# A change to a kernel

A Trainium2 kernel in raw Bass. Each change is traced through the code before it is run; then its result is given, and at the end why.

## The inputs

From the reference program:

~~~python
kernel_name = 'mk_gnn_ffn_d2_gnn_r32_11a4a8'
~~~

The reference program's inputs, by name, type and shape:

~~~text
x: float32 [256, 512]
src: int32 [8448]
dst: int32 [8448]
edge_type_4: int32 [8448]
edge_weight: float32 [8448]
L0_gnn_W: float32 [512, 512]
L0_gnn_b: float32 [512]
L0_gnn_diffusion_weights: float32 [4]
L0_ffn_ln1_g: float32 [512]
L0_ffn_ln1_b: float32 [512]
L0_ffn_Wq: float32 [512, 512]
L0_ffn_bq: float32 [512]
L0_ffn_Wk: float32 [512, 512]
L0_ffn_bk: float32 [512]
L0_ffn_Wv: float32 [512, 512]
L0_ffn_bv: float32 [512]
L0_ffn_Wo: float32 [512, 512]
L0_ffn_bo: float32 [512]
L0_ffn_gate_W: float32 [512, 8]
L0_ffn_gate_b: float32 [8]
L0_ffn_W1: float32 [8, 512, 2048]
L0_ffn_b1: float32 [8, 2048]
L0_ffn_W2: float32 [8, 2048, 512]
L0_ffn_b2: float32 [8, 512]
L1_gnn_W_self: float32 [512, 512]
L1_gnn_b_self: float32 [512]
L1_gnn_W_rel: float32 [4, 512, 512]
L1_gnn_b_rel: float32 [4, 512]
L1_gnn_ln1_g: float32 [512]
L1_gnn_ln1_b: float32 [512]
L1_gnn_ln2_g: float32 [512]
L1_gnn_ln2_b: float32 [512]
L1_gnn_W_ffn1: float32 [512, 1024]
L1_gnn_b_ffn1: float32 [1024]
L1_gnn_W_ffn2: float32 [1024, 512]
L1_gnn_b_ffn2: float32 [512]
L1_ffn_W: float32 [7, 160, 160]
L1_ffn_b: float32 [7, 160]
~~~

## The kernel

This version passes the check below. Parts that the changes do not touch are left out, as marked.

~~~python
from contextlib import ExitStack
import numpy as np
import concourse.bass as bass
from concourse import mybir
ALU = mybir.AluOpType
ACT = mybir.ActivationFunctionType
F32 = mybir.dt.float32
BF16 = mybir.dt.bfloat16
F16 = mybir.dt.float16
I32 = mybir.dt.int32
AX_X = mybir.AxisListType.X
ds = bass.ds
P = 128
N = 256
D = 512
NT = N // P
KD = D // P
H, HD = 8, 64
NE, FF = 8, 2048
NF = FF // P
R = 4
F2 = 2 * D
NF2 = F2 // P
EDGES = 8448
CH = EDGES // P
GC = 3
NG = CH // GC
GX = NE - 2
GPE = 3
EARLY = NG - GX * GPE
WD = 32
NW = N // WD
UNROLL = 11
# ... lines 34 to 40 stand in the diff
ROUND = 12582912.0
SLOT = 4096
V_BQ, V_BK, V_BF1, V_GA, V_GB = 0, 4, 8, 16, 22
NV = 28
# ... lines 45 to 48 left out
def build(nc, a):
    with ExitStack() as ctx:
        def sb(name, shape, dt=F32):
            return ctx.enter_context(nc.sbuf_tensor(name, shape, dt))
        def sem(name):
            return ctx.enter_context(nc.semaphore(name))
        ps = ctx.enter_context(nc.psum_tensor("ps", [P, 8, 512], F32))
# ... lines 56 to 60 left out
        rel = sb("rel", [P, NT, N * R])
        iota = sb("iota", [P, N * R], F16)
        ident = sb("ident", [P, P])
        ones = sb("ones", [P, P])
        onesb = sb("onesb", [P, P], BF16)
        trib = sb("trib", [P, P], BF16)
        rowsA = sb("rowsA", [P, 4, D])
        misc = sb("misc", [P, NM])
        vec = sb("vec", [P, NV])
        ebias = sb("ebias", [P, 2, NF + KD])
        Q0 = 32
        brow = sb("brow", [Q0 + R + 1, D])
        srow = sb("srow", [Q0 + R + 1, N])
        b0row, biasR = brow[0:1, :], brow[Q0:Q0 + R + 1, :]
        rrow, rsum5 = srow[0:1, :], srow[Q0:Q0 + R + 1, :]
        edge_w = sb("edge_w", [P, CH])
        srcf = sb("srcf", [P, CH])
        dstf = sb("dstf", [P, CH])
        span = sb("span", [CH, 2])
        winf = sb("winf", [1, 4, NG])
        key = sb("key", [P, CH])
        gatew = sb("gatew", [P, KD, NE])
        desc8 = sb("desc8", [P, NE])
# ... lines 84 to 93 left out
        g8 = sb("g8", [P, 4, NT, NE])
        picks = sb("picks", [P, NT, 2, NE], BF16)
        cnt = sb("cnt", [1, 2 * NE], I32)
# ... lines 97 to 103 left out
        def view(base, at, shape, dt=None):
            n = int(np.prod(shape))
            v = base[:, at:at + n]
            if len(shape) == 2:
                v = v.rearrange("p (a b) -> p a b", a=shape[0])
            elif len(shape) == 3:
                v = v.rearrange("p (a b c) -> p a b c", a=shape[0], b=shape[1])
# ... lines 111 to 116 left out
        B, S, A, M1, Q = (view(s7, i * 512, (NT, N)) for i in range(5))
# ... lines 118 to 120 left out
        onehot = s6[:, 1024:1024 + UNROLL * N].bitcast(BF16).rearrange("p (s a n) -> p s a n", s=UNROLL, a=2)
# ... lines 122 to 125 left out
        perm = view(pre, free, (NT, N))
        permT = view(pre, free + 512, (NT, N))
        rowsAf = rowsA[:].rearrange("p a n -> p (a n)")
        srcoh = [view(rowsAf, b * GC * N, (GC, N)) for b in range(2)]
# ... lines 130 to 135 stand in the diff
        sorted_rows = view(pre, 0, (NT, D))
        Wrel = ring[:, 0:2, :].rearrange("p s n -> p (s n)").rearrange("p (r k n) -> p r k n", r=R, k=KD)
        Wself = view(ring[:, 2, :], 0, (KD, D))
        rowsB = view(ring[:, 2, :], KD * D, (4, D))
# ... lines 140 to 142 left out
        GWA = view(ring[:, 5, :], 0, (GL, GE))
        GWB = view(ring[:, 5, :], GL * GE, (GL, GE))
        GW0 = ring[0:3, 5, 2 * GL * GE:2 * GL * GE + GE]
        UT = view(pre, 0, (KD, R, N))
        hT = view(pre, NF * N, (NF2, N))
        ghA = pre[:, NF * N + NF2 * N:NF * N + NF2 * N + 4 * N].rearrange("p (l q n) -> p l q n", l=2, q=2)
        ghB = pre[:, NF * N + NF2 * N + 4 * N:NF * N + NF2 * N + 8 * N].rearrange("p (l q n) -> p l q n", l=2, q=2)
        h0T = pre[0:3, NF * N + NF2 * N + 8 * N:NF * N + NF2 * N + 10 * N]
        outrow = view(pre, NF * N, (NT, D))
        x_in, edge_in, w0_in, small_in, rows_in, gate_in = map(sem, ("x_in", "edge_in", "w0_in", "small_in", "rows_in", "gate_in"))
        qkvo_in = [sem(f"w{c}_in") for c in "qkvo"]
        slot_in = [sem(f"slot{j}_in") for j in range(8)]
        half_done = sem("half_done")
        ebias_in = [sem(f"ebias{s}_in") for s in range(2)]
# ... lines 157 to 162 stand in the diff
        act_step = sem("act_step")
        ln_var, ln_rstd = sem("ln_var"), sem("ln_rstd")
        adj_built, adj_used = sem("adj_built"), sem("adj_used")
        b_ready, bt_done, a_ready, m1_done, m1_ready, m2_done, q2_ready, h_out, h_row, h_scaled, l0_done = map(sem, (
            "b_ready", "bt_done", "a_ready", "m1_done", "m1_ready", "m2_done", "q2_ready", "h_out", "h_row", "h_scaled",
# ... lines 168 to 170 left out
        zeroed = sem("zeroed")
        rel_cleared = sem("rel_cleared")
        xn_ready = sem("xn_ready")
# ... lines 174 to 179 left out
        sort_ready_act = sem("sort_ready_act")
        o_done, gate_done, gate_max, gate_exp, route_ready, cum_done, cnt_ready, perm_ready = map(
            sem, ("o_done", "gate_done", "gate_max", "gate_exp", "route_ready", "cum_done", "cnt_ready", "perm_ready"))
        sort_done, sort_ready, permt_done, permt_ready = map(sem, ("sort_done", "sort_ready", "permt_done", "permt_ready"))
# ... lines 184 to 186 left out
        dstt_done, span_ready, spant_done, win_ready = map(sem, ("dstt_done", "span_ready", "spant_done", "win_ready"))
        group_built, group_done, group_added = map(sem, ("group_built", "group_done", "group_added"))
# ... lines 189 to 194 left out
        layer_done = [sem(f"layer_tile{t}_done") for t in range(NT)]
        units_ready = [sem(f"units_tile{t}_ready") for t in range(NT)]
# ... lines 197 to 201 left out
                run(WIDTHS[0])
            with eng.Else():
                run(WIDTHS[1])
        block = ctx.enter_context(nc.Block())
# ... lines 206 to 212 stand in the diff
            sp.dma_start(gatew[:], a["gate_W"].rearrange("(k p) n -> p k n", p=P)).then_inc(gate_in, 16)
            def load_slot(i, j):
                sp.dma_start(ring[:, j, :], a["experts"][ds(2 * i + j // 4, 1), j % 4].rearrange("a p n -> p (a n)"))\
                    .then_inc(slot_in[j], 16)
            def load_bias(i, s):
                sp.dma_start(ebias[:, s, :], a["expert_b"][ds(2 * i + s, 1)].rearrange("a p n -> p (a n)"))\
# ... lines 219 to 223 left out
            sp.wait_ge(ort_done, 2)
            load_slot(0, 6)
            sp.wait_ge(group_done, EARLY)
            load_slot(0, 7)
            with sp.Fori(1, NE // 2) as i:
                for s in range(2):
                    before = 2 * i + s - 2
                    for half in range(2):
                        sp.wait_ge(h_done, before * NF + NF // 2 * (half + 1))
                        load_slot(i, 4 * s + half)
                    sp.wait_ge(half_done, before + 1)
                    load_slot(i, 4 * s + 2)
                    sp.wait_ge(e2_done, before + 2)
                    load_slot(i, 4 * s + 3)
                    sp.wait_ge(outs_ready, before + 2)
                    load_bias(i, s)
            sp.wait_ge(h_done, (NE - 1) * NF)
            sp.dma_start(Wrel, a["W_rel"].rearrange("r (k p) n -> p r k n", p=P)).then_inc(wrel_in, 16)
            sp.wait_ge(half_done, NE - 1)
            sp.dma_start(Wself, a["W_self"].rearrange("(k p) n -> p k n", p=P)).then_inc(wself_in, 16)
            sp.dma_start(rowsB, a["rowsB"][0:4, :].partition_broadcast(P)).then_inc(rowsb_in, 16)
            sp.wait_ge(e2_done, NE)
            sp.dma_start(Wf1, a["W_f1"].rearrange("(k p) n -> p k n", p=P)).then_inc(wf1_in, 16)
            sp.wait_ge(h_done, NE * NF - NF // 2)
            sp.dma_start(Wf2, a["W_f2"].rearrange("(k p) n -> p k n", p=P)).then_inc(wf2_in, 16)
            sp.wait_ge(h_done, NE * NF)
            sp.dma_start(GWA, a["GW"].rearrange("l p n -> p l n")).then_inc(gw_in, 16)
            sp.dma_start(GWB, a["GWB"].rearrange("l p n -> p l n")).then_inc(gw_in, 16)
            sp.dma_start(GW0, a["GW0"]).then_inc(gw_in, 16)
            sp.dma_start(rowF2, a["rowsB"][4, :].partition_broadcast(P)).then_inc(rowsb_in, 16)
            sp.wait_ge(out_ready, 1)
            sp.dma_start(a["out"].rearrange("(t p) d -> p t d", p=P), outrow).then_inc(out_done, 16)
            sp.wait_ge(out_done, 16)
        @block.gpsimd
        def _(pool):
# ... lines 259 to 262 left out
            nc.gpsimd.tensor_scalar(ln0[:, 0, :], ln0[:, 3, :], -1.0 / D, None, ALU.mult).then_inc(mean0, 1)
            pool.wait_ge(sq0, 1)
            pool.wait_ge(consts, 1)
            nc.gpsimd.tensor_scalar(ln0[:, 1, :], ln0[:, 4, :], 1.0 / D, EPS, ALU.mult, ALU.add).then_inc(pool_step, 1)
# ... lines 267 to 270 left out
            nc.gpsimd.tensor_tensor(ln0[:, 5, :], ln0[:, 2, :], ln0[:, 0, :], ALU.mult).then_inc(rstd0, 1)
# ... lines 272 to 275 left out
            nc.gpsimd.memset(ones[:], 1.0).then_inc(consts, 1)
            nc.gpsimd.memset(onesb[:], 1.0).then_inc(consts, 1)
# ... lines 278 to 286 left out
            for t in range(NT):
                nc.gpsimd.memset(rel[:, t, :], 0.0).then_inc(group_added, 1)
            pool.wait_ge(consts, 8)
            pool.wait_ge(group_added, NT)
# ... lines 291 to 293 left out
            for n in range(NT * 6):
                if n == NT:
                    pool.wait_ge(k_done, 1)
                    nc.gpsimd.memset(sortT[:, :, N:2 * N], 0.0).then_inc(zeroed, 1)
# ... lines 298 to 302 left out
                nc.gpsimd.tensor_scalar(vpe[:, t:t + 1], mv[:, t, 1:2], EPS, None, ALU.add).then_inc(pool_step, 1)
# ... lines 304 to 307 left out
        def _(act):
            act.dma_start(x[:], a["x"].rearrange("(t p) d -> p t d", p=P)).then_inc(x_in, 16)
            act.dma_start(vec[:], a["vec"]).then_inc(small_in, 16)
            act.dma_start(b0row, a["b0"]).then_inc(small_in, 16)
# ... lines 312 to 333 left out
            for t in range(NT):
                act.wait_ge(h_out, t + 1)
# ... lines 336 to 346 left out
            for j in range(KD):
                ins = nc.scalar.activation(kT[:, j, :], ps[:, 2 + j // 2, (j % 2) * N:(j % 2 + 1) * N], ACT.Identity,
                                           bias=vec[:, V_BK + j:V_BK + j + 1])
            ins.then_inc(k_ready, 1)
            def exponentials(h):
# ... lines 352 to 354 left out
                for t in range(NT):
                    ins = nc.scalar.activation(prob[:, h % 3, t, :], ps[:, h % 3, t * N:(t + 1) * N], ACT.Exp,
                                               bias=sm[:, h % 3, t:t + 1], accum_out=attsum[:, t, h:h + 1])
# ... lines 358 to 374 left out
            for t in range(NT):
                ins = nc.scalar.activation(g8[:, 1, t, :], g8[:, 0, t, :], ACT.Exp, bias=sm[:, 5, t:t + 1],
# ... lines 377 to 380 left out
            nc.scalar.activation(sortT[:, 2:4, 0:N], ps[:, 3, :].rearrange("p (k n) -> p k n", k=2), ACT.Copy)\
                .then_inc(sort_ready_act, 1)
            act.wait_ge(cnt_ready, 1)
            with act.Fori(0, NE // 2) as i:
                for s in range(2):
                    e = 2 * i + s
                    n = act.value_load(cnt[0:1, ds(NE + e, 1)], min_val=0, max_val=N)
                    def gelus(w):
                        act.wait_ge(ebias_in[s], 16 * i + 16)
                        act.wait_ge(e2_done, e + 1)
                        for f in range(NF):
                            act.wait_ge(h_done, e * NF + f + 1)
                            nc.scalar.activation(hidT[:, f, 0:w], ps[:, f % HB, 0:w], ACT.Gelu_apprx_tanh,
                                                 bias=ebias[:, s, f:f + 1]).then_inc(hid_ready, 1)
# ... lines 395 to 401 left out
            for n in range(NT * NF2):
                t, f = divmod(n, NF2)
                if n == NF2 - 2:
                    columns(xnT, 0, 1, xt_done, NT * 3 + 2, xt_ready)
                act.wait_ge(f1_done, n + 1)
                nc.scalar.activation(hT[:, f, t * P:(t + 1) * P], ps[:, 4 + n % 4, 0:P], ACT.Gelu,
# ... lines 408 to 419 stand in the diff
            def adj_chunk(c, s, **flags):
                pe.wait_ge(adj_built, c + 1)
                for t in range(NT):
                    ins = mm(ps[:, t, 0:N], onehot[:, s, 0, t * P:(t + 1) * P], onehot[:, s, 1, :], **flags)
                ins.then_inc(adj_used, 1)
            def transposes(bank, src, t, ready, count, done):
                pe.wait_ge(ready, count)
                for k in range(KD):
                    ins = nc.tensor.transpose(ps[:, bank + t, k * P:(k + 1) * P], src[:, t, k * P:(k + 1) * P], ident[:])
                ins.then_inc(done, 1)
# ... lines 430 to 439 stand in the diff
            pe.wait_ge(consts, CONSTS)
            pe.wait_ge(xn0_ready, 1)
            for k in range(KD):
                for t in range(NT):
                    at = (k % 2) * N + t * P
                    ins = nc.tensor.transpose(ps[:, 2 + k // 2, at:at + P], xn[:, t, k * P:(k + 1) * P], ident[:])
            ins.then_inc(xt0_done, 1)
            adj_turn(3 * UNROLL)
# ... lines 448 to 462 stand in the diff
                    for m in range(NT):
                        ins = mm(ps[:, bank, t * N:(t + 1) * N], A[:, m, t * P:(t + 1) * P], src[:, m, :],
                                 start=m == 0, stop=m == NT - 1)
# ... lines 466 to 468 left out
            for t in range(NT):
                for k in range(NT):
                    ins = mm(ps[:, 2 + t, :], Q[:, k, t * P:(t + 1) * P], hR[:, k, :], start=k == 0, stop=k == NT - 1)
                ins.then_inc(l0_done, 1)
            pe.wait_ge(dstf_ready, 1)
            nc.tensor.transpose(ps[0:CH, 6, 0:P], dstf[:], ident[:]).then_inc(dstt_done, 1)
            def project_columns(w, bank, at, size):
                for j in range(KD):
                    for k in range(KD):
                        to = (j % 2) * N + at
                        ins = mm(ps[:, bank + j // 2, to:to + size], w[:, k, j * P:(j + 1) * P],
                                 xnT[:, k, at:at + size], start=k == 0, stop=k == KD - 1)
                return ins
            for n, (w, bank, done) in enumerate(((Wq, 4, q_done), (Wk, 2, k_done))):
                pe.wait_ge(qkvo_in[n], 16)
                if n == 0:
                    for t in range(NT):
                        transposes(0, xn, t, xn_ready, t + 1, xt_done)
                        pe.wait_ge(xt_ready, t + 1)
                        ins = project_columns(w, bank, t * P, P)
                else:
                    ins = project_columns(w, bank, 0, N)
                ins.then_inc(done, 1)
                if n == 0:
                    pe.wait_ge(span_ready, 1)
                    for m in range(2):
                        ins = nc.tensor.transpose(ps[0:1, 7, m * CH:(m + 1) * CH], span[:, m:m + 1], ident[0:CH, 0:CH])
                    ins.then_inc(spant_done, 1)
            def values(t):
                for k in range(KD):
                    ins = mm(ps[:, 6 + t, :], xnT[:, k, t * P:(t + 1) * P], Wv[:, k, :], start=k == 0, stop=k == KD - 1)
                ins.then_inc(v_done, 1)
            def scores(h):
# ... lines 502 to 504 left out
                for t in range(NT):
                    ins = mm(ps[:, h % 3, t * N:(t + 1) * N], qT[p0:p0 + HD, j, t * P:(t + 1) * P], kT[p0:p0 + HD, j, :],
                             start=True, stop=True)
                ins.then_inc(score_done, 1)
            def weighted(h):
                pe.wait_ge(probt_ready[h % 2], h // 2 + 1)
                for t in range(NT):
                    for u in range(NT):
                        ins = mm(ps[:, 6 + t, h * HD:(h + 1) * HD], probT[:, h % 2, u, t * P:(t + 1) * P],
# ... lines 514 to 521 left out
            pe.wait_ge(win_ready, 1)
# ... lines 523 to 542 left out
            for t in range(NT):
                pe.wait_ge(ot_ready, t + 1)
                for k in range(KD):
                    ins = mm(ps[:, 4 + t, :], oT[:, k, t * P:(t + 1) * P], Wo[:, k, :], start=k == 0, stop=k == KD - 1)
                ins.then_inc(o_done, 1)
            def group_window(out, sources, weights):
                for t in range(NT):
                    for c in range(GC):
                        ins = mm(out[:, t * WD * R:(t + 1) * WD * R], sources[:, c, t * P:(t + 1) * P],
                                 weights[:, c, :], start=c == 0, stop=c == GC - 1)
# ... lines 553 to 560 stand in the diff
            early_group(1)
            for t in range(NT):
                if t == 1:
                    transposes(2, xn, t, xn_ready, NT + 2, xt_done)
                pe.wait_ge(xt_ready, NT + t + 1)
                for k in range(KD):
# ... lines 567 to 584 stand in the diff
                    ins = mm(ps[:, 2 + j // 2, (j % 2) * N:(j % 2 + 1) * N], xn[:, k, j * P:(j + 1) * P], perm[:, k, :],
                             start=k == 0, stop=k == NT - 1)
# ... lines 587 to 597 stand in the diff
                pe.wait_ge(group_added, n + 1)
                group_window(ps[:, HB + b, :], srcoh[b], relrhs[b]).then_inc(group_done, 1)
            def hidden(i, s, e, off, w, groups):
# ... lines 601 to 606 stand in the diff
                        pe.wait_ge(hid_ready, e * NF + f - HB + 1)
                    w1 = ring[:, q, :].rearrange("p (k n) -> p k n", k=KD)
                    for k in range(KD):
                        ins = mm(ps[:, f % HB, 0:w], w1[:, k, fi * P:(fi + 1) * P], sortT[:, k, ds(off, w)],
# ... lines 611 to 614 left out
            def output(i, s, e, w):
                for f in range(NF):
# ... lines 617 to 624 left out
                    for j in range(KD):
                        ins = mm(ps[:, 4 + j, 0:w], w2[:, fi, j * P:(j + 1) * P], hidT[:, f, 0:w],
# ... lines 627 to 631 left out
            def expert(i, s, groups, between=None):
                e = 2 * i + s
                off = pe.value_load(cnt[0:1, ds(e, 1)], min_val=0, max_val=N)
                n = pe.value_load(cnt[0:1, ds(NE + e, 1)], min_val=0, max_val=N)
# ... lines 636 to 639 left out
            def degrees():
                for c in range(2):
                    for t in range(NT):
                        ins = mm(ps[:, HB + c, :], ones[:], rel[:, t, c * 512:(c + 1) * 512], start=t == 0, stop=t == NT - 1)
                ins.then_inc(deg_done, 1)
            with pe.Fori(0, GX // 2) as i:
# ... lines 646 to 648 left out
            with pe.If(wide > 0):
                with pe.Fori(0, NG) as g:
                    with pe.Fori(0, NW) as w:
                        pe.wait_ge(srcoh_built, g + 1)
                        pe.wait_ge(relrhs_built, g * NW + w + 1)
                        group_window(ps[:, HB, :], srcoh[0], relrhs[0]).then_inc(win_done, 1)
                pe.wait_ge(win_added, NG * NW)
            with pe.Else():
                pe.wait_ge(group_added, NG + NT)
# ... lines 658 to 666 left out
            pe.wait_ge(outs_ready, NE + 1)
# ... lines 668 to 683 left out
            for u in range(NT):
                pe.wait_ge(xn_ready, NT * 2 + u + 1)
# ... lines 686 to 732 left out
            def features(t):
                pe.wait_ge(feat_ready, t + 1)
                for q in range(2):
                    at = t * N + q * P
                    ins = nc.tensor.transpose(ps[0:3, 4, at:at + P], feat[:, q, t, :], ident[:])
                ins.then_inc(feat_done, 1)
            def layer(l, t):
                if l == 0:
                    pe.wait_ge(h0_ready, t + 1)
                    mm(ps[:, 2 * t, 0:N], GW0[:, 0:GA], h0T[:, t * N:(t + 1) * N], start=True, stop=True)
                    mm(ps[0:GB, 2 * t + 1, 0:N], GW0[:, GA:GE], h0T[:, t * N:(t + 1) * N], start=True, stop=True)\
                        .then_inc(layer_done[t], 1)
                    return
                pe.wait_ge(units_ready[t], 2 * l)
                hA, hB = ghA[:, (l - 1) % 2, t, :], ghB[:, (l - 1) % 2, t, :]
                if l < GL - 1:
                    mm(ps[:, 2 * t, 0:N], GWA[:, l, 0:GA], hA, start=True, stop=False)
                    mm(ps[:, 2 * t, 0:N], GWB[:, l, 0:GA], hB, start=False, stop=True)
                    mm(ps[0:GB, 2 * t + 1, 0:N], GWA[:, l, GA:GE], hA, start=True, stop=False)
                    mm(ps[0:GB, 2 * t + 1, 0:N], GWB[:, l, GA:GE], hB, start=False, stop=True).then_inc(layer_done[t], 1)
                else:
                    for q in range(2):
                        o = ps[:, 5, q * NT + t:q * NT + t + 1]
                        mm(o, hA[:, q * P:(q + 1) * P], GWA[:, l, RESULT:RESULT + 1], start=True, stop=False)
                        ins = mm(o, hB[:, q * P:(q + 1) * P], GWB[:, l, RESULT:RESULT + 1], start=False, stop=True)
# ... lines 758 to 760 left out
            for l in range(GL + LAG):
                if l < GL:
                    layer(l, 0)
                if l == LAG:
                    features(1)
                if l >= LAG:
                    layer(l - LAG, 1)
        @block.vector
        def _(dve):
            V = nc.vector
            steps = [0]
            def link(ins):
                steps[0] += 1
                ins.then_inc(dve_step, 1)
                dve.wait_ge(dve_step, steps[0])
            norms = [0]
            def measure(src, t):
                link(V.bn_stats(stats[:, t, :], src[:, t, :]))
# ... lines 779 to 785 stand in the diff
                measure(xn, t)
                dve.wait_ge(ln_var, norms[0])
# ... lines 788 to 813 stand in the diff
                diag = S[:, t, t * P:(t + 1) * P]
                ins = V.tensor_tensor(diag, diag, ident[:], ALU.add)
            link(ins)
            link(V.tensor_reduce(sm[:, 8, :], S, AX_X, ALU.add))
            link(V.tensor_scalar(sm[:, 8, :], sm[:, 8, :], 1.0, None, ALU.max))
            link(V.reciprocal(sm[:, 9, :], sm[:, 8, :]))
            for t in range(NT):
                ins = V.tensor_scalar(A[:, t, :], S[:, t, :], sm[:, 9, t:t + 1], None, ALU.mult)
            ins.then_inc(a_ready, 1)
            dve.wait_ge(rows_in, 32)
            link(V.tensor_scalar(Q, S, misc[:, M_DW + 1:M_DW + 2], None, ALU.mult))
            dve.wait_ge(m1_done, 1)
            V.tensor_copy(M1, ps[:, 7, :].rearrange("p (t n) -> p t n", t=NT)).then_inc(m1_ready, 1)
            dve.wait_ge(m1_ready, 1)
            link(V.scalar_tensor_tensor(Q, M1, misc[:, M_DW + 2:M_DW + 3], Q, ALU.mult, ALU.add))
            dve.wait_ge(m2_done, 1)
# ... lines 830 to 841 stand in the diff
            dve.wait_ge(xn_ready, NT)
            dve.wait_ge(xt_done, 2)
            link(V.tensor_tensor(xn[:], xn[:], rowsA[:, RA_BO, :].unsqueeze(1).broadcast_to([P, NT, D]), ALU.add))
            dve.wait_ge(small_in, 48)
            dve.wait_ge(q_done, 1)
            for j in range(KD):
                ins = V.tensor_scalar(qT[:, j, :], ps[:, 4 + j // 2, (j % 2) * N:(j % 2 + 1) * N],
                                      vec[:, V_BQ + j:V_BQ + j + 1], HD ** -0.5, ALU.add, ALU.mult)
            ins.then_inc(q_ready, 1)
            dve.wait_ge(spant_done, 1)
            for m, op in enumerate((ALU.min, ALU.max)):
                link(V.tensor_reduce(winf[:, m, :], ps[0:1, 7, m * CH:(m + 1) * CH].rearrange("p (g c) -> p g c", c=GC), AX_X, op))
            link(V.tensor_scalar(winf[:, 0, :], winf[:, 0, :], float(N - WD), None, ALU.min))
            link(V.tensor_tensor(winf[:, 2, :], winf[:, 1, :], winf[:, 0, :], ALU.subtract))
            link(V.tensor_reduce(winf[:, 3, 0:1], winf[:, 2, :], AX_X, ALU.max))
            V.tensor_scalar(win[:, 0:NG], winf[:, 0, :], float(R), None, ALU.mult)
            V.tensor_scalar(win[:, NG:], winf[:, 3, 0:1], float(WD), None, ALU.is_ge).then_inc(win_ready, 1)
            dve.wait_ge(win_ready, 1)
# ... lines 860 to 863 left out
            def weights(out, first, col):
                for c in range(GC):
                    ins = V.tensor_scalar(out[:, c, :], iota[:, ds(col, WD * R)], key[:, ds(first + c, 1)],
                                          edge_w[:, ds(first + c, 1)], ALU.is_equal, ALU.mult)
                return ins
            def add_window(bank, col, at=0):
                part = rel[:, :, ds(col, WD * R)]
# ... lines 871 to 876 stand in the diff
                weights(early_relrhs[g], g * GC, early_windows[g]).then_inc(group_built, 1)
            def row_max(h):
                dve.wait_ge(score_done, h + 1)
                link(V.tensor_reduce(sm[:, 4, :], ps[:, h % 3, :].rearrange("p (t n) -> p t n", t=NT), AX_X, ALU.max))
                V.tensor_scalar(sm[:, h % 3, :], sm[:, 4, :], -1.0, None, ALU.mult).then_inc(neg_max, 1)
# ... lines 882 to 885 left out
            V.tensor_tensor(vR, ps[:, 6:8, :], rowsA[:, RA_BV, :].unsqueeze(1).broadcast_to([P, NT, D]), ALU.add).then_inc(v_ready, 1)
# ... lines 887 to 897 left out
            for t in range(NT):
                V.tensor_tensor(oR[:, t, :].rearrange("p (h d) -> p h d", h=H), ps[:, 6 + t, :].rearrange("p (h d) -> p h d", h=H),
                                attsum[:, t, :].unsqueeze(2).broadcast_to([P, H, HD]), ALU.mult).then_inc(or_ready, 1)
            for t in range(NT):
                dve.wait_ge(o_done, t + 1)
                link(V.tensor_tensor(xn[:, t, :], ps[:, 4 + t, :], xn[:, t, :], ALU.add))
                normalise_affine(xn, t, rowsA[:, RA_G, :], rowsA[:, RA_B, :]).then_inc(xn_ready, 1)
            dve.wait_ge(gate_done, 1)
            link(V.tensor_tensor(g8[:, 0], ps[:, 4, 0:NT * NE].rearrange("p (t e) -> p t e", t=NT),
                                 misc[:, M_GATE:M_GATE + NE].unsqueeze(1).broadcast_to([P, NT, NE]), ALU.add))
            link(V.tensor_reduce(sm[:, 4, :], g8[:, 0], AX_X, ALU.max))
            V.tensor_scalar(sm[:, 5, :], sm[:, 4, :], -1.0, None, ALU.mult).then_inc(gate_max, 1)
            dve.wait_ge(gate_exp, 1)
            link(V.reciprocal(sm[:, 10, :], sm[:, 6, :]))
            def per_token(m):
                return sm[:, m, :].unsqueeze(2).broadcast_to([P, NT, NE])
            experts8 = desc8[:].unsqueeze(1).broadcast_to([P, NT, NE])
            link(V.tensor_tensor(g8[:, 1], g8[:, 1], per_token(10), ALU.mult))
            link(V.tensor_reduce(sm[:, 7, :], g8[:, 1], AX_X, ALU.max))
            link(V.tensor_tensor(g8[:, 2], g8[:, 1], per_token(7), ALU.is_ge))
            link(V.tensor_tensor(g8[:, 2], g8[:, 2], experts8, ALU.mult))
            link(V.tensor_reduce(sm[:, 11, :], g8[:, 2], AX_X, ALU.max))
            V.tensor_tensor(picks[:, :, 0, :], experts8, per_token(11), ALU.is_lt)
            ins = V.tensor_tensor(picks[:, :, 1, :], experts8, per_token(11), ALU.is_equal)
# ... lines 922 to 924 left out
            V.tensor_copy(cnt[:], ps[0:1, 5, NT * NE:(NT + 2) * NE]).then_inc(cnt_ready, 1)
            link(V.tensor_tensor(g8[:, 3], picks[:, :, 1, :], ps[:, 5, 0:NT * NE].rearrange("p (t e) -> p t e", t=NT), ALU.mult))
            link(V.tensor_reduce(sm[:, 9, :], g8[:, 3], AX_X, ALU.add))
            for t in range(NT):
                ins = V.tensor_scalar(perm[:, t, :], iota[:, 0:N], sm[:, 9, t:t + 1], None, ALU.is_equal)
            ins.then_inc(perm_ready, 1)
# ... lines 931 to 937 stand in the diff
                e = 2 * i + s
                def build(m):
                    n, b = EARLY + e * GPE + m, (s * GPE + m) % 2
                    sources(srcoh[b], n * GC)
                    weights(relrhs[b], n * GC, window(n)).then_inc(group_built, 1)
                def add(m):
                    n, b = EARLY + e * GPE + m, (s * GPE + m) % 2
                    col = window(n)
                    dve.wait_ge(group_done, n + 1)
                    dve.wait_ge(group_added, n + NT)
                    add_window(HB + b, col).then_inc(group_added, 1)
                if groups:
                    build(0)
                    for m in range(1, GPE):
                        build(m)
                        add(m - 1)
                    add(GPE - 1)
# ... lines 955 to 957 left out
                n = dve.value_load(cnt[0:1, ds(NE + e, 1)], min_val=0, max_val=N)
                def place(w):
# ... lines 960 to 962 left out
                    for j in range(KD):
                        ins = V.tensor_scalar(outsT[:, j, ds(off, w)], ps[:, 4 + j, 0:w],
                                              ebias[:, s, NF + j:NF + j + 1], None, ALU.add)
                    ins.then_inc(outs_ready, 1)
                by_width(dve, n, place)
            def by_degree():
                dve.wait_ge(deg_done, 1)
                sums = ps[:, HB:HB + 2, :].rearrange("p c (d r) -> p (c d) r", r=R)
                link(V.tensor_reduce(degt, sums, AX_X, ALU.add))
                link(V.tensor_tensor(mask5, ps[Q0:Q0 + R, HB:HB + 2, :].rearrange("p c (d r) -> p (c d) r", r=R),
                                     ident[Q0:Q0 + R, Q0:Q0 + R].unsqueeze(1).broadcast_to([R, N, R]), ALU.mult))
                link(V.tensor_scalar(degt, degt, 1.0, None, ALU.max))
                link(V.reciprocal(degt, degt))
                link(V.tensor_reduce(rsum5[0:R, :], mask5, AX_X, ALU.add))
                link(V.tensor_tensor(rsum5[0:R, :], rsum5[0:R, :], degt[Q0:Q0 + R, :], ALU.mult))
                for t in range(NT):
                    v = rel[:, t, :].rearrange("p (d r) -> p d r", r=R)
                    ins = V.tensor_tensor(v, v, degt.unsqueeze(2).broadcast_to([P, N, R]), ALU.mult)
                ins.then_inc(rel_ready, 1)
            dve.wait_ge(cnt_ready, 1)
            with dve.Fori(0, GX // 2) as i:
# ... lines 984 to 986 left out
            with dve.If(wide > 0):
                dve.wait_ge(group_added, NG + NT)
                V.memset(rel[:], 0.0).then_inc(rel_cleared, 1)
                dve.wait_ge(rel_cleared, 1)
                with dve.Fori(0, NG) as g:
                    sources(srcoh[0], g * GC).then_inc(srcoh_built, 1)
                    with dve.Fori(0, NW) as w:
                        weights(relrhs[0], g * GC, w * (WD * R)).then_inc(relrhs_built, 1)
                        dve.wait_ge(win_done, g * NW + w + 1)
                        add_window(HB, w * (WD * R)).then_inc(win_added, 1)
                        dve.wait_ge(win_added, g * NW + w + 1)
            with dve.Else():
                dve.wait_ge(group_added, NG + NT)
            def back():
                dve.wait_ge(permt_done, 1)
                V.tensor_copy(permT, ps[:, HB, :].rearrange("p (u n) -> p u n", u=NT)).then_inc(permt_ready, 1)
            expert(NE // 2 - 1, 0, groups=False, between=by_degree)
# ... lines 1004 to 1013 stand in the diff
                V.tensor_copy(UT[:, f, :, c * P:(c + 1) * P], ps[:, 4 + n % 4, :].rearrange("p (d r) -> p r d", r=R))\
                    .then_inc(ut_ready, 1)
            dve.wait_ge(rowsb_in, 32)
            for t in range(NT):
                dve.wait_ge(h1_done, t + 1)
                link(V.tensor_tensor(xn[:, t, :], ps[:, 2 + t, :], xn[:, t, :], ALU.add))
                normalise_affine(xn, t, rowsB[:, RB_G1, :], rowsB[:, RB_B1, :]).then_inc(xn_ready, 1)
            link(V.memset(ghB, 0.0))
            dve.wait_ge(xn_ready, NT * 4)
            dve.wait_ge(xt_done, 8)
            link(V.tensor_tensor(xn[:], xn[:], rowF2.unsqueeze(1).broadcast_to([P, NT, D]), ALU.add))
            link(V.tensor_tensor(x[:], x[:], rowsB[:, RB_B2, :].unsqueeze(1).broadcast_to([P, NT, D]), ALU.add))
            for t in range(NT):
# ... lines 1027 to 1032 stand in the diff
                link(V.tensor_reduce(nibm[:, t], nib[:, t], AX_X, ALU.max))
                V.tensor_scalar(nib[:, t, :, 0], nibm[:, t], 0.0, None, ALU.is_gt)
                link(V.tensor_scalar(nib[:, t, :, 1], nibm[:, t], -1.0, 16.0, ALU.mult, ALU.add))
                for q in range(2):
                    V.tensor_tensor(feat[:, q, t, 0:2], nib[:, t, q::2, 0], nib[:, t, q::2, 1], ALU.mult)
# ... lines 1038 to 1042 left out
            link(V.tensor_scalar(sm[:, 0, :], xn[:, :, 1], 0.5, 2.0, ALU.is_ge, ALU.mult))
            link(V.tensor_tensor(m2[:], m2[:], sm[:, 0, :], ALU.mult))
            for t in range(NT):
                ins = V.tensor_scalar(xn[:, t, P:D], x[:, t, P:D], mv[:, t, 0:1], rstd[:, t:t + 1], ALU.subtract, ALU.mult)
            link(ins)
            link(V.tensor_tensor(outrow, x[:], xn[:], ALU.add))
# ... lines 1049 to 1056 stand in the diff
                                 ALU.add, ALU.add))
            link(V.tensor_scalar(res[:], res[:], -ROUND, 0.0, ALU.add, ALU.max))
            link(V.tensor_scalar(res[:], res[:], 15.0, None, ALU.min))
            for q in range(2):
                for t in range(NT):
                    link(V.tensor_scalar(oh16[:, q * NT + t, :], iota[:, 0:16], res[:, q, t:t + 1], m2[:, t:t + 1],
                                         ALU.is_equal, ALU.mult))
            for q in range(2):
                for t in range(NT):
                    o = outrow[:, t, P + 16 * q:P + 16 * (q + 1)]
                    ins = V.tensor_tensor(o, o, oh16[:, q * NT + t, :], ALU.add)
            ins.then_inc(out_ready, 1)
def kernel(**inputs):
# ... lines 1070 to 1073 left out
    def pad_rows(m):
        return np.concatenate([m, np.zeros((P - m.shape[0], m.shape[1]), m.dtype)], 0)
# ... lines 1076 to 1079 left out
    experts = np.concatenate([
        g["L0_ffn_W1"].reshape(NE, KD, P, 2, FF // 2).transpose(0, 3, 2, 1, 4).reshape(NE, 2, P, SLOT),
        g["L0_ffn_W2"].reshape(NE, 2, NF // 2, P, D).transpose(0, 1, 3, 2, 4).reshape(NE, 2, P, SLOT)], 1)
    zero = np.zeros(NM - NE - 4 - 1, np.float32)
    arrays = {
        "x": g["x"],
        "edges": np.stack([g[n].reshape(CH, P).T for n in ("src", "dst", "edge_type_4")], 1),
        "edge_w": g["edge_weight"].reshape(CH, P).T,
# ... lines 1088 to 1091 left out
        "expert_b": np.concatenate([g["L0_ffn_b1"].reshape(NE, NF, P), g["L0_ffn_b2"].reshape(NE, KD, P)], 1).transpose(0, 2, 1),
# ... lines 1093 to 1097 left out
        "GWB": np.concatenate([GW[:, GA:], np.zeros((GL, P - GB, GE), np.float32)], 1),
# ... lines 1099 to 1117 left out
~~~

## The check

Each version is built for the chip and then run in the instruction-level simulator with its race detector on. The run must end, and the outputs must be finite and agree with the reference within bounds. A version can fail by a data race, a semaphore race, a deadlock, NaN or inf, wrong values, a read of memory that it has not written, or a refusal by the build. The simulator fills memory that was never written with NaN and refuses most reads of bytes that still belong to an earlier tile. The race detector takes semaphore waits and drains, with what follows from them, as order. Queue order serves between TensorE's matmuls and transposes, except in the row-tile case below; on another engine it does not order a compute instruction's write after an earlier compute instruction's read, whatever the distance. It also counts as data races, when nothing orders them, two engines on one PSUM bank and 32-partition quadrant, reads included; two matmuls from different row tiles of one tiling mode into one bank and quadrant; and two Pool instructions in which different Q7 cores both read or both write the same 16 partitions, the cores being counted from each operand's start partition. A wait on an engine's compute instruction covers its earlier compute instructions. Most reads of SBUF or PSUM bytes last written under another tensor's name are refused, padding included.

## Change 1, to the kernel above

~~~diff
--- before.py
+++ after.py
@@ -34,7 +34,7 @@
 WIDTHS = (128, 256)
 GE, GL = 160, 7
 GA, GB = P, GE - P
-LAG = 3
+LAG = 2
 OPCODE = 27
 RESULT = 2
 EPS = 1e-5
@@ -130,6 +130,7 @@
         relrhs = [view(rowsAf, 2 * GC * N, (GC, WD * R)), view(pre, free + 1024, (GC, WD * R))]
         early_srcoh = [view(pre, g * GC * N, (GC, N)) for g in range(EARLY)]
         early_relrhs = [view(s7, 2560 + g * GC * WD * R, (GC, WD * R)) for g in range(EARLY)]
+        early_out = [(6, 0), (6, N), (7, 0), (4, 0)]
         edge_i = s6[:, 0:3 * CH].bitcast(I32).rearrange("p (a c) -> p a c", a=3)
         degt = xn[:, 0, 0:N]
         mask5 = xnT[Q0:Q0 + R].rearrange("p k n -> p (k n)").rearrange("p (d r) -> p d r", r=R)
@@ -157,6 +158,7 @@
         wrel_in, wself_in, wf1_in, wf2_in, gw_in, rowsb_in = map(
             sem, ("wrel_in", "wself_in", "wf1_in", "wf2_in", "gw_in", "rowsb_in"))
         out_done = sem("out_done")
+        edgew_in = sem("edgew_in")
         consts, iota_ready = sem("consts"), sem("iota_ready")
         pool_step = sem("pool_step")
         dve_step = sem("dve_step")
@@ -206,7 +208,7 @@
         @block.sync
         def _(sp):
             sp.dma_start(edge_i, a["edges"]).then_inc(edge_in, 16)
-            sp.dma_start(edge_w[:], a["edge_w"]).then_inc(edge_in, 16)
+            sp.dma_start(edge_w[:], a["edge_w"]).then_inc(edgew_in, 16)
             sp.dma_start(W0, a["W0"].rearrange("(k p) n -> p k n", p=P)).then_inc(w0_in, 16)
             for n, w in enumerate((Wq, Wk, Wv, Wo)):
                 sp.dma_start(w, a["Wqkvo"][n].rearrange("(k p) n -> p k n", p=P)).then_inc(qkvo_in[n], 16)
@@ -408,12 +410,18 @@
                                      bias=vec[:, V_BF1 + f:V_BF1 + f + 1]).then_inc(f1_ready, 1)
             act.wait_ge(feat_done, 1)
             nc.scalar.activation(h0T[:, 0:N], ps[0:3, 4, 0:N], ACT.Copy).then_inc(h0_ready, 1)
-            for l in range(GL - 1):
-                act.wait_ge(layer_done[0], l + 1)
-                nc.scalar.activation(ghA[:, l % 2, 0, :], ps[:, 0, 0:N], ACT.Relu,
-                                     bias=vec[:, V_GA + l:V_GA + l + 1]).then_inc(units_ready[0], 1)
-                nc.scalar.activation(ghB[0:GB, l % 2, 0, :], ps[0:GB, 1, 0:N], ACT.Relu,
-                                     bias=vec[0:GB, V_GB + l:V_GB + l + 1]).then_inc(units_ready[0], 1)
+            def units(out, src, at, l, t):
+                nc.scalar.activation(out, src, ACT.Relu, bias=vec[0:out.shape[0], at + l:at + l + 1]).then_inc(units_ready[t], 1)
+            for step in range(GL - 1 + LAG):
+                l = step
+                if l < GL - 1:
+                    act.wait_ge(layer_done[0], l + 1)
+                    units(ghA[:, l % 2, 0, :], ps[:, 0, 0:N], V_GA, l, 0)
+                    units(ghB[0:GB, l % 2, 0, :], ps[0:GB, 1, 0:N], V_GB, l, 0)
+                l = step - LAG
+                if l >= 0:
+                    act.wait_ge(layer_done[1], l + 1)
+                    units(ghB[0:GB, l % 2, 1, :], ps[0:GB, 3, 0:N], V_GB, l, 1)
         @block.tensor
         def _(pe):
             mm = nc.tensor.matmul
@@ -430,10 +438,11 @@
             def adj_turn(first, start=False, stop=False):
                 for s in range(UNROLL):
                     adj_chunk(first + s, s, start=start and s == 0, stop=stop and s == UNROLL - 1)
-            def project(t):
-                for k in range(KD):
+            def project(t, parts):
+                for k in parts:
                     mm(ps[:, 4 + t, :], xnT[:, k, t * P:(t + 1) * P], W0[:, k, :], start=k == 0, stop=False)
-                mm(ps[:, 4 + t, :], ones[0:1, :], b0row, start=False, stop=True).then_inc(h_out, 1)
+                if KD - 1 in parts:
+                    mm(ps[:, 4 + t, :], ones[0:1, :], b0row, start=False, stop=True).then_inc(h_out, 1)
             adj_turn(0, start=True)
             with pe.Fori(1, 3) as i:
                 adj_turn(i * UNROLL)
@@ -448,15 +457,16 @@
             pe.wait_ge(xt0_ready, 1)
             pe.wait_ge(w0_in, 16)
             pe.wait_ge(small_in, 48)
-            project(0)
+            project(0, range(KD))
             adj_turn(4 * UNROLL)
+            project(1, range(KD // 2))
             adj_turn(5 * UNROLL, stop=True)
-            pe.wait_ge(b_ready, 1)
-            for t in range(NT):
-                for u in range(NT):
+            for u in range(NT):
+                pe.wait_ge(b_ready, u + 1)
+                for t in range(NT):
                     ins = nc.tensor.transpose(ps[:, 6, t * N + u * P:t * N + (u + 1) * P], B[:, u, t * P:(t + 1) * P], ident[:])
             ins.then_inc(bt_done, 1)
-            project(1)
+            project(1, range(KD // 2, KD))
             for src, bank, ready, done in ((S, 7, a_ready, m1_done), (M1, 6, m1_ready, m2_done)):
                 pe.wait_ge(ready, 1)
                 for t in range(NT):
@@ -553,8 +563,8 @@
                 return ins
             def early_group(g):
                 pe.wait_ge(group_built, g + 1)
-                at = g % 2 * N
-                group_window(ps[:, 6 + g // 2, at:at + N], early_srcoh[g], early_relrhs[g]).then_inc(group_done, 1)
+                bank, at = early_out[g]
+                group_window(ps[:, bank, at:at + N], early_srcoh[g], early_relrhs[g]).then_inc(group_done, 1)
             pe.wait_ge(gate_in, 16)
             early_group(0)
             transposes(2, xn, 0, xn_ready, NT + 1, xt_done)
@@ -567,18 +577,19 @@
                     ins = mm(ps[:, 4, t * NE:(t + 1) * NE], xnT[:, k, t * P:(t + 1) * P], gatew[:, k, :],
                              start=k == 0, stop=k == KD - 1)
             ins.then_inc(gate_done, 1)
-            for g in range(EARLY // 2, EARLY):
+            for g in range(2, EARLY - 1):
                 early_group(g)
             pe.wait_ge(route_ready, 1)
-            for t in range(NT):
-                for u in range(t + 1):
-                    mm(ps[:, 5, t * NE:(t + 1) * NE], (trib if u == t else onesb)[:], picks[:, u, 1, :], start=u == 0, stop=False)
-                for u in range(NT):
-                    mm(ps[:, 5, t * NE:(t + 1) * NE], onesb[:], picks[:, u, 0, :], start=False, stop=u == NT - 1)
+            places = ps[:, 5, 0:NT * NE].rearrange("p (t e) -> p t e", t=NT)
+            mm(places, trib[:], picks[:, :, 1, :], start=True, stop=False)
+            mm(places[:, 1], onesb[:], picks[:, 0, 1, :], start=False, stop=False)
+            for u in range(NT):
+                mm(places, onesb[:], picks[:, u, 0, :].unsqueeze(1).broadcast_to([P, NT, NE]), start=False, stop=u == NT - 1)
             for u in range(NT):
                 ins = mm(ps[:, 5, NT * NE:(NT + 2) * NE], onesb[:], picks[:, u].rearrange("p a e -> p (a e)"),
                          start=u == 0, stop=u == NT - 1)
             ins.then_inc(cum_done, 1)
+            early_group(EARLY - 1)
             pe.wait_ge(perm_ready, 1)
             for j in range(KD):
                 for k in range(NT):
@@ -587,11 +598,7 @@
                 if j == 0:
                     ins.then_inc(e2_done, 1)
             ins.then_inc(sort_done, 1)
-            pe.wait_ge(sort_ready, 1)
-            pe.wait_ge(sort_ready_act, 1)
-            pe.wait_ge(win_ready, 1)
             pe.wait_ge(cnt_ready, 1)
-            pe.wait_ge(zeroed, 1)
             def group(e, s, m):
                 n, b = EARLY + e * GPE + m, (s * GPE + m) % 2
                 pe.wait_ge(group_built, n + 1)
@@ -601,6 +608,10 @@
                 for f in range(NF):
                     half, fi = divmod(f, NF // 2)
                     q = 4 * s + half
+                    if f == 0:
+                        pe.wait_ge(sort_ready, 1)
+                        pe.wait_ge(sort_ready_act, 1)
+                        pe.wait_ge(zeroed, 1)
                     if fi == 0:
                         pe.wait_ge(slot_in[q], 16 * i + 16)
                     if f >= HB:
@@ -779,7 +790,6 @@
                 norms[0] += 1
                 V.bn_aggr(mv[:, t, :], stats[:, t, :]).then_inc(ln_var, 1)
             def normalise(src, t, width=D):
-                measure(src, t)
                 dve.wait_ge(ln_rstd, norms[0])
                 return V.tensor_scalar(xn[:, t, 0:width], src[:, t, 0:width], mv[:, t, 0:1], rstd[:, t:t + 1], ALU.subtract, ALU.mult)
             def normalise_affine(out, t, gain, shift):
@@ -788,26 +798,28 @@
                 link(V.scalar_tensor_tensor(xn[:, t, :], xn[:, t, :], mv[:, t, 0:1], gain, ALU.subtract, ALU.mult))
                 dve.wait_ge(ln_rstd, norms[0])
                 return V.scalar_tensor_tensor(out[:, t, :], xn[:, t, :], rstd[:, t:t + 1], shift, ALU.mult, ALU.add)
-            dve.wait_ge(edge_in, 32)
+            dve.wait_ge(edge_in, 16)
             link(V.tensor_copy(srcf[:], edge_i[:, 0, :]))
             V.tensor_copy(dstf[:], edge_i[:, 1, :]).then_inc(dstf_ready, 1)
             dve.wait_ge(dstf_ready, 1)
-            link(V.tensor_copy(key[:], edge_i[:, 2, :]))
-            link(V.scalar_tensor_tensor(key[:], dstf[:], float(R), key[:], ALU.mult, ALU.add))
             dve.wait_ge(iota_ready, 1)
             def adj_chunk(c, s):
                 V.tensor_scalar(onehot[:, s, 0, :], iota[:, 0:N], srcf[:, ds(c, 1)], None, ALU.is_equal)
                 V.tensor_scalar(onehot[:, s, 1, :], iota[:, 0:N], dstf[:, ds(c, 1)], None, ALU.is_equal).then_inc(adj_built, 1)
-            for s in range(UNROLL):
-                adj_chunk(s, s)
-            with dve.Fori(1, CH // UNROLL) as i:
-                for s in range(UNROLL):
-                    dve.wait_ge(adj_used, (i - 1) * UNROLL + s + 1)
-                    adj_chunk(i * UNROLL + s, s)
+            turn = 2 * UNROLL
+            for c in range(turn):
+                if c >= UNROLL:
+                    dve.wait_ge(adj_used, c - UNROLL + 1)
+                adj_chunk(c, c % UNROLL)
+            with dve.Fori(1, CH // turn) as i:
+                for c in range(turn):
+                    dve.wait_ge(adj_used, i * turn + c - UNROLL + 1)
+                    adj_chunk(i * turn + c, c % UNROLL)
             dve.wait_ge(adj_used, CH)
             dve.wait_ge(consts, CONSTS)
-            V.tensor_scalar(B, ps[:, 0:2, 0:N], 1.0, None, ALU.min).then_inc(b_ready, 1)
-            dve.wait_ge(b_ready, 1)
+            for t in range(NT):
+                V.tensor_scalar(B[:, t, :], ps[:, t, 0:N], 1.0, None, ALU.min).then_inc(b_ready, 1)
+            dve.wait_ge(b_ready, NT)
             dve.wait_ge(bt_done, 1)
             link(V.tensor_tensor(S, B, ps[:, 6, :].rearrange("p (t n) -> p t n", t=NT), ALU.max))
             for t in range(NT):
@@ -830,12 +842,21 @@
             V.scalar_tensor_tensor(Q, ps[:, 6, :].rearrange("p (t n) -> p t n", t=NT), misc[:, M_DW + 3:M_DW + 4], Q,
                                    ALU.mult, ALU.add).then_inc(q2_ready, 1)
             dve.wait_ge(x_in, 16)
-            for t in range(NT):
+            def diffused(t):
                 dve.wait_ge(h_scaled, t + 1)
                 dve.wait_ge(l0_done, t + 1)
                 link(V.scalar_tensor_tensor(xn[:, t, :], ps[:, 2 + t, :], sm[:, 9, t:t + 1], xn[:, t, :], ALU.mult, ALU.add))
+            def residual(t):
                 link(V.scalar_tensor_tensor(x[:, t, :], xn[:, t, :], 0.0, x[:, t, :], ALU.max, ALU.add))
-                normalise(x, t).then_inc(xn_ready, 1)
+                measure(x, t)
+            diffused(0)
+            residual(0)
+            diffused(1)
+            normalise(x, 0).then_inc(xn_ready, 1)
+            residual(1)
+            normalise(x, 1).then_inc(xn_ready, 1)
+            link(V.tensor_copy(key[:], edge_i[:, 2, :]))
+            link(V.scalar_tensor_tensor(key[:], dstf[:], float(R), key[:], ALU.mult, ALU.add))
             dve.wait_ge(dstt_done, 1)
             V.tensor_reduce(span[:, 0:1], ps[0:CH, 6, 0:P], AX_X, ALU.min)
             V.tensor_reduce(span[:, 1:2], ps[0:CH, 6, 0:P], AX_X, ALU.max).then_inc(span_ready, 1)
@@ -871,6 +892,7 @@
                 return V.tensor_tensor(part, ps[:, bank, at:at + NT * WD * R].rearrange("p (t n) -> p t n", t=NT), part, ALU.add)
             def window(n):
                 return dve.value_load(win[0:1, ds(n, 1)], min_val=0, max_val=(N - WD) * R)
+            dve.wait_ge(edgew_in, 16)
             early_windows = [window(n) for n in range(EARLY)]
             for g in range(EARLY):
                 sources(early_srcoh[g], g * GC)
@@ -931,7 +953,8 @@
             for g in range(EARLY):
                 dve.wait_ge(group_done, g + 1)
                 dve.wait_ge(group_added, g + NT)
-                add_window(6 + g // 2, early_windows[g], g % 2 * N).then_inc(group_added, 1)
+                bank, at = early_out[g]
+                add_window(bank, early_windows[g], at).then_inc(group_added, 1)
             dve.wait_ge(sort_done, 1)
             V.tensor_copy(sortT[:, 0:2, 0:N], ps[:, 2, :].rearrange("p (k n) -> p k n", k=2)).then_inc(sort_ready, 1)
             def expert(i, s, groups, between=None):
@@ -1004,10 +1027,15 @@
             expert(NE // 2 - 1, 1, groups=False, between=back)
             dve.wait_ge(outst_done, 1)
             V.tensor_copy(sorted_rows[:, 0, :], ps[:, 0, :]).then_inc(rows_ready, 1)
-            for t in range(NT):
+            def experts_added(t):
                 dve.wait_ge(l0ffn_done, t + 1)
                 link(V.scalar_tensor_tensor(x[:, t, :], ps[:, 2 + t, :], sm[:, 7, t:t + 1], x[:, t, :], ALU.mult, ALU.add))
-                normalise(x, t).then_inc(xn_ready, 1)
+            experts_added(0)
+            measure(x, 0)
+            experts_added(1)
+            normalise(x, 0).then_inc(xn_ready, 1)
+            measure(x, 1)
+            normalise(x, 1).then_inc(xn_ready, 1)
             for n in range(2 * KD):
                 f, c = divmod(n, 2)
                 dve.wait_ge(u_done, n + 1)
@@ -1027,6 +1055,7 @@
                 dve.wait_ge(f2_done, t + 1)
                 link(V.tensor_tensor(xn[:, t, :], ps[:, 2 + t, :], xn[:, t, :], ALU.add))
                 link(normalise_affine(x, t, rowsB[:, RB_G2, :], x[:, t, :]))
+                measure(x, t)
                 link(normalise(x, t, P))
                 link(V.scalar_tensor_tensor(nib[:, t], xn[:, t, 64:128].rearrange("p (a b) -> p a b", a=4), 0.5,
                                             desc16[:], ALU.is_gt, ALU.mult))
@@ -1049,8 +1078,6 @@
             for l in range(GL - 1):
                 dve.wait_ge(layer_done[1], l + 1)
                 V.tensor_scalar(ghA[:, l % 2, 1, :], ps[:, 2, 0:N], vec[:, V_GA + l:V_GA + l + 1], 0.0,
-                                ALU.add, ALU.max).then_inc(units_ready[1], 1)
-                V.tensor_scalar(ghB[0:GB, l % 2, 1, :], ps[0:GB, 3, 0:N], vec[0:GB, V_GB + l:V_GB + l + 1], 0.0,
                                 ALU.add, ALU.max).then_inc(units_ready[1], 1)
             dve.wait_ge(g_done, NT)
             link(V.tensor_scalar(res[:], ps[:, 5, 0:2 * NT].rearrange("p (q t) -> p q t", q=2), misc[:, M_B6:M_B6 + 1], ROUND,
~~~

### Trace

1. Hunks in order.
- `LAG` becomes 2. `early_out` maps early groups to PSUM (6,0), (6,256), (7,0), (4,0).
- `edge_w` gets its own semaphore `edgew_in`.
- ACT takes over `ghB[...,1,:]`, reading bank 3 and incrementing `units_ready[1]`.
- `project` is split by k; `project(1)` opens in bank 5 before the last adjacency turn; B transposes follow `b_ready` u+1.
- Group 3 moves to bank 4, after `cum_done`. `places` becomes four matmuls in bank 5.
- The waits on `sort_ready`, `sort_ready_act`, `zeroed` move into `hidden` at f 0; a wait on `win_ready` goes.
- DVE: `measure` leaves `normalise`, `key` is built later, one-hot turns are 22 long, B is written per tile, the two LN pairs interleave, and the DVE `ghB` write goes.

2. LAG. PE runs l = 0..8. At l=2 it issues layer(2,0), features(1), layer(0,1); at l=8, layer(6,1). ACT runs steps 0..7: tile 0 units l=0..5 at steps 0..5, tile 1 units l=0..5 at steps 2..7. Can the two wait in a circle? At step 2 ACT does tile 0's l=2 units, then waits `layer_done[1]` >= 1, which layer(0,1) gives. PE's layer(3,0) needs `units_ready[0]` >= 6, complete before that ACT wait. Then layer(1,1) needs `units_ready[1]` >= 2: one from ACT, one from DVE, both released by layer(0,1). At the end, step 7 waits `layer_done[1]` >= 6, given by layer(5,1) at l=7, and layer(6,1) needs 12. No circle.

3. Can different increments satisfy `units_ready[1]` >= 2l? DVE's next increment waits `layer_done[1]` l+1, and layer(l,1) itself waits for 2l. So at most 2l increments exist when that wait is pending; all must arrive. PE runs matmuls in order, so the increment on the bank 3 matmul covers the bank 2 one.

4. Banks of this tail: ACT reads 0, 1 and 3, DVE reads 2. Two engines never share a bank in a level, and PE overwrites only after the units count. Buffer reuse: units l write slot l%2, last read by layer(l-1,1), covered by `layer_done[1]` >= l+1. Rows GB..127 of `ghB` keep the zeros from `link(V.memset(ghB, 0.0))`, earlier than `feat_ready`, which layer(0,1) follows through features(1). The bias is `vec[0:out.shape[0], ...]`, 32 rows for GB, same start partition. The functions agree: Relu(x+b) against add then max 0.

5. features(1) writes bank 4 while ACT may be copying `ps[0:3, 4, 0:N]`? layer(0,0) waits `h0_ready` >= 1, incremented by that copy, before features(1). The tile 1 copy lines are left out and unchanged.

6. Edges. `wait_ge(edge_in, 16)` now matches one DMA of 16. `edge_w` is first read in `weights`, and `dve.wait_ge(edgew_in, 16)` stands before the first. Any further waiter on `edge_in` would be in left-out lines; none is printed.

7. One-hots: turn 22, CH 66, `Fori(1, 3)`. First pass: c=11 waits `adj_used` 1, c=21 waits 11. i=1, c=0 waits 12, which is chunk 11, the last in slot 0. i=2, c=21 waits 55; chunk 65 in slot 10 follows chunk 54. Exact. PE still consumes 11+22+11+11+11 = 66.

8. `project(1, range(2))` leaves bank 5 open while the adjacency matmuls go to banks 0 and 1. Those have no start flag on bank 5, and the transposes write bank 6. Nothing clears bank 5's bits; `range(2, 4)` has start False and adds, then the `ones` row ends it. `h_out` is incremented only where KD-1 is in parts, so twice overall.

9. B: tile 0 gives `b_ready` 1, tile 1 gives 2. The u=0 transposes read only `B[:, 0]`, u=1 only `B[:, 1]`; bank 6 addresses are the old ones. DVE waits for NT before reading B.

10. `key` moves behind the second normalise. Its source is `edge_i`, `s6[:, 0:198]`. Could those bytes be reused meanwhile? `onehot` starts at column 1024, so it misses them. `B, S, A, M1, Q` lie in s7. ACT's k write waits for PE's k projection, which follows `span_ready`, incremented by DVE after `key`; qT is written later by DVE itself. `hR` is the open question: ACT fills it after `h_out`, before this read, and its view is in left-out lines. Nothing printed puts it over s6 columns 0 to 197, so no fault can be claimed, though doubt remains. `key` is first read in `weights`, after its link.

11. LN order, first pair: measure(x,0) makes norms 1, diffused(1) touches `xn[:, 1]`, normalise(x,0) waits `ln_rstd` 1. measure(x,1) makes 2, normalise(x,1) waits 2. Tiles still alternate 0, 1, as the six-pair Pool loop expects. residual(0)'s link completes before `xn[:, 0]` is overwritten. The second pair has the same pattern; the degree reads of `degt` in xn are followed by linked waits before normalise. The last block calls `measure(x, t)` right before `normalise(x, t, P)`, as before.

12. `places`, t=0: trib on picks[0,1] plus onesb on picks[0,0] and picks[1,0]. t=1: trib on picks[1,1], onesb on picks[0,1], plus both picks[u,0]. These are the old sums. The first matmul covers all 16 columns with start True, so later partial adds find bits set. The Trainium skill's PSUM page says a start flag clears bits and not data, so the count group at columns 16..31 leaves the places intact. The moving operand with step 0 reads 2x8 elements, matching the output.

13. Early group 3 in bank 4: is DVE still reading the gate there? PE has passed `route_ready`, incremented after g8 was taken from bank 4. While PE writes bank 4, DVE reads bank 5. DVE adds group 3 after `group_done` 4, and PE issues it before waiting for `perm_ready`, so no deadlock. The next writer is `output`, into `ps[:, 4 + j, 0:w]`. However, PE reaches it only after `group` has waited `group_built` 5, which DVE increments after every early add in its order, and that wait covers earlier DVE instructions. This closes it.

14. Moved waits: `hidden` reads `sortT` and overwrites banks 0 to 3 only after f 0's three waits. Groups read `srcoh` and `relrhs`, guarded by `group_built`. `pe.wait_ge(win_ready, 1)` still stands earlier in PE's queue. `cnt_ready` precedes `value_load`.

15. Weighing. No printed line yields a failure. The riskiest new access is DVE's add of early group 3 in bank 4 against `output`'s later write there, closed by `pe.wait_ge(group_built, n + 1)`. The remaining uncertainty is the delayed read of `edge_i` beside the unseen placement of `hR`. The forecast is a pass.

Verdict before the run: it passes the check (chance of passing: 66 in 100).

### Result

The version passed the check.

## Why change 1 passed

A near version failed with a data race:

~~~text
PsumBankConflict: PSUM bank conflict (core 0): DVE READ(ps) and the earlier PE WRITE(ps) both use PSUM bank 7, partitions 0-31, and nothing orders them: the earlier instruction is PE instruction #375 and engine DVE is only synchronized with PE instructions through #369.
Prior Instruction I-1283 :  PE Matmult out=[dt.float32@ps_set+3968:[[4096, 128], [1, 128]]] in=[dt.float32@ring_set+32640:[[32768, 128], [1, 128]], dt.float32@pre_set+2944:[[10240, 128], [1, 128]]] start_tensor_calc=False stop_tensor_calc=True tile_size=(128, 128) tile_position=(0, 0)  update:S[group_done]++1
[cut]
~~~

From that version to this one:

~~~diff
--- before.py
+++ after.py
@@ -131,4 +131,5 @@
         early_srcoh = [view(pre, g * GC * N, (GC, N)) for g in range(EARLY)]
         early_relrhs = [view(s7, 2560 + g * GC * WD * R, (GC, WD * R)) for g in range(EARLY)]
+        early_out = [(6, 0), (6, N), (7, 0), (4, 0)]
         edge_i = s6[:, 0:3 * CH].bitcast(I32).rearrange("p (a c) -> p a c", a=3)
         degt = xn[:, 0, 0:N]
@@ -563,6 +564,6 @@
             def early_group(g):
                 pe.wait_ge(group_built, g + 1)
-                at = g % 2 * N
-                group_window(ps[:, 6 + g // 2, at:at + N], early_srcoh[g], early_relrhs[g]).then_inc(group_done, 1)
+                bank, at = early_out[g]
+                group_window(ps[:, bank, at:at + N], early_srcoh[g], early_relrhs[g]).then_inc(group_done, 1)
             pe.wait_ge(gate_in, 16)
             early_group(0)
@@ -953,5 +954,6 @@
                 dve.wait_ge(group_done, g + 1)
                 dve.wait_ge(group_added, g + NT)
-                add_window(6 + g // 2, early_windows[g], g % 2 * N).then_inc(group_added, 1)
+                bank, at = early_out[g]
+                add_window(bank, early_windows[g], at).then_inc(group_added, 1)
             dve.wait_ge(sort_done, 1)
             V.tensor_copy(sortT[:, 0:2, 0:N], ps[:, 2, :].rearrange("p (k n) -> p k n", k=2)).then_inc(sort_ready, 1)
~~~

The weakest place is early group 3. The change moves it behind `cum_done`: `early_group(EARLY - 1)` is now issued after the routing matmuls. DVE adds group 2 after only `dve.wait_ge(group_done, g + 1)`, which is 3, so group 3's matmuls may still be running.

`early_out = [(6, 0), (6, N), (7, 0), (4, 0)]` keeps that safe. DVE reads banks 6 and 7 while PE writes bank 4. DVE's gate read of bank 4 comes before the `route_ready` increment that PE waits for (that increment is in left-out lines), and its add of group 3 waits `group_done` 4.

The near version used `6 + g // 2`, so groups 2 and 3 shared bank 7. Its message names PE #375, output offset 3968 = 7·512 + 384, incrementing `group_done`: group 3's last matmul. Group 3 is 2·3 = 6 matmuls, and DVE is ordered only through #369, likely the matmul carrying `cum_done`. Of the printed DVE reads of bank 7 at this point, only group 2's add fits: group 3's add waits `group_done` 4, which #375 itself raises. Disjoint columns do not help: the check and the Trainium skill's PSUM page both count bank and quadrant.

In the original kernel group 3 was issued before the `cum_done` matmuls. DVE's wait on `cum_done` is in left-out lines, but likely covered it.

On a chip. No chip run of this version is shown, and a pass in the simulator leaves that open.

The trace in hindsight. Step 13 asked about bank 4 and closed it, which supports the pass. It missed why the bank changed: group 2's add in bank 7.

False: step 13, "While PE writes bank 4, DVE reads bank 5". After that DVE can also add groups 0 to 2 from banks 6 and 7, since those adds need `group_done` only up to 3. Step 15 then ranks `output`'s write against group 3's add as riskiest; the near run points to group 3 against group 2's add. Step 11's "Tiles still alternate 0, 1" does not hold for all six pairs: the last block calls `normalise_affine(x, t, ...)` and then `measure(x, t)` for each tile, so its four measurements go 0, 0, 1, 1. The change keeps that order, so the verdict is not affected.

Resting on unprinted lines: the value of `HB` (steps 13, 14), the place of the `route_ready` increment (step 13), the placement of `hR` (step 10), other `edge_in` waiters (step 6), the tile 1 copy (step 5), Pool's tile order (step 11). The pass shows, for the simulator only, that none of these led to a fault.

To carry over. When a PE accumulation group is moved past the semaphore that used to cover it, list which PSUM banks the other engine may read before its next wait on that group. A neighbouring result in the same bank and quadrant that it reads before that wait conflicts even at disjoint columns.
